# A change to a kernel

A Trainium2 kernel in raw Bass. Each change is traced through the code before it is run; then its result is given, and at the end why.

## The inputs

From the reference program:

~~~python
kernel_name = 'mk_decoder_preln_d1_seqx_r4_f0c10a'
~~~

The reference program's inputs, by name, type and shape:

~~~text
x: float32 [8, 256, 512]
ctx_2048: float32 [8, 256, 512]
mask_BxS2_if1: int32 [8, 256]
L0_attn_w_qkv: float32 [1536, 512]
L0_attn_w_swiglu: float32 [4096, 512]
L0_attn_w_out: float32 [512, 2048]
L0_xattn_w_q: float32 [512, 512]
L0_xattn_w_k: float32 [128, 512]
L0_xattn_w_v: float32 [128, 512]
L0_xattn_w_o: float32 [512, 512]
L0_xattn_b_o: float32 [512]
L0_ffn_gate_w: float32 [8, 512]
L0_ffn_w1: float32 [8, 256, 512]
L0_ffn_w2: float32 [8, 512, 256]
L0_ffn_w3: float32 [8, 256, 512]
L0_ffn_ws1: float32 [256, 512]
L0_ffn_ws2: float32 [512, 256]
L0_ffn_ws3: float32 [256, 512]
~~~

## The kernel

This version passes the check below. Parts that the changes do not touch are left out, as marked.

~~~python
from contextlib import ExitStack
import concourse.bass as bass
from concourse import mybir
from concourse.alu_op_type import AluOpType as ALU
ACT = mybir.ActivationFunctionType
AX = mybir.AxisListType
F32 = mybir.dt.float32
F32R = mybir.dt.float32r
U32 = mybir.dt.uint32
I32 = mybir.dt.int32
P = 128
D = 512
KB = D // P
BATCH, SEQ = 8, 256
TPB = SEQ // P
TILES = BATCH * TPB
DFF = 2048
GROUP = 256
JB = GROUP // P
MLP_GROUPS = DFF // GROUP
EXPERTS = 8
# ... lines 22 to 27 stand in the diff
UNITS = 3 * KVG
LN_EPS = 1e-5
RMS_EPS = 1.1920929e-07
MASKED = -1e37
SLOT_QKV, SLOT_MLP, SLOT_X = 0, 2, 2 + MLP_GROUPS
SLOT_O = SLOT_X + 1
SLOT_MOE = SLOT_X + 2
SLOTS = SLOT_MOE + 1 + EXPERTS
def after(eng, sem, value):
    if not (isinstance(value, int) and value <= 0):
        eng.wait_ge(sem, value)
# ... lines 39 to 42 left out
    if name[0] == "n":
        return "own" if name[1] == "0" else "out"
    return "out" if name[:2] in ("oT", "wo") else "in"
ORDER = list(PIECES.values())
PIECE_BANKS = 2
IN_BANK = [len(ORDER[k::PIECE_BANKS]) for k in range(PIECE_BANKS)]
# ... lines 49 to 54 stand in the diff
        return 4 * quad + r, range(4), 0
    j, part = divmod(r - 4, 2)
    return 4 * quad + j, range(2 * part, 2 * part + 2), 1
QUAD_ENDS = (3, 11, 15, 23)
def hold(eng, sem, value, settled):
    eng.wait_ge(sem, value)
    eng.sem_inc(settled, 1)
class Chain:
    def __init__(self, eng, sem, base=0, per=None, settled=None):
        self.eng, self.sem, self.base, self.n, self.per, self.settled = eng, sem, base, 0, per, settled
    def mark(self, ins):
        self.n += 1
        ins.then_inc(self.sem, 1)
        return self.n
    def wait(self, n):
        self.eng.wait_ge(self.sem, self.base + n)
        if self.settled is not None:
            self.eng.sem_inc(self.settled, 1)
    def link(self, ins):
        self.wait(self.mark(ins))
    def done(self):
        assert self.per is None or self.n == self.per, (self.n, self.per)
def decoder_layer(nc: bass.Bass, x, weights, ctx_t, mask, out):
    with ExitStack() as es:
        start = (nc.sbuf_base + 63) // 64 * 64
        place = [start]
        def at(name, shape, dt, off=None):
            size = 4
            for n in shape[1:]:
                size *= n
            if off is None:
                off = place[0]
                place[0] += (size + 31) // 32 * 32
            assert off + size <= nc.sbuf_usable_end, (name, off + size)
            return nc.alloc_sbuf_tensor_at(name, shape, dt, offset=off)
        acc = at("acc", [P, TILES, D], F32)
        feat_at = place[0]
        feat = at("feat", [P, 2, KB, BATCH * SEQ], F32R)
        wsplit = at("wsplit", [P, 2, 2, SLOT], F32R)
        raw0_at = place[0]
        wraw = at("wraw", [P, 2, SLOT], F32)
        raw1_at = raw0_at + 4 * SLOT
        ident = at("ident", [P, P], F32)
# ... lines 98 to 104 stand in the diff
        iota8 = at("iota8", [P, EXPERTS], F32)
        comb = at("comb", [P, TILES, EXPERTS], F32)
        stats = at("stats", [P, TPB, 6], F32)
        mv = at("mv", [P, TPB, 2], F32)
        ln = at("ln", [P, TPB, 8], F32)
        rq = at("rq", [P, 8], F32)
        sums = at("sums", [P, 4], F32)
# ... lines 112 to 126 stand in the diff
        sg = at("sg", [P, JB, CHUNK], F32)
        mlp_end = place[0]
        hd = at("hd", [P, TPC, D], F32)
        gl = at("gl", [P, 8, TPC, EXPERTS], F32)
        gs = at("gs", [P, 4, TPC], F32)
        gi = at("gi", [P, TPC, EXPERTS], U32)
        region(temp_at)
        q4 = at("q4", [P, HEADS, 4, HD], F32)
        v32 = at("v32", [P, 2, TPB, KVG, 2 * HD], F32)
# ... lines 136 to 159 left out
        assert place[0] <= feat_at + 65536
        ps = es.enter_context(nc.psum_tensor("ps", [P, 8, 512], F32))
        names = set()
        def sem(name):
            assert name not in names
            names.add(name)
            return es.enter_context(nc.semaphore(name))
        raw_loaded = [sem(f"raw_loaded{p}") for p in range(2)]
        w_ready = [sem(f"w_ready{p}") for p in range(2)]
        w_free = [sem(f"w_free{p}") for p in range(2)]
        pool_self = sem("pool_self")
# ... lines 171 to 181 stand in the diff
            "S", "mx", "P", "PT_ps", "O", "o_raw", "n_ps", "rden")}
        piece_read = [sem(f"c_piece_read{k}") for k in range(PIECE_BANKS)]
        PT_read = [sem(f"c_PT_read{k}") for k in range(2)]
        d = {n: sem("d_" + n) for n in (
            "iota", "stats", "rstd", "h", "hT_ps", "hT_hi", "hT", "dve", "pool", "logit", "copied", "shifted", "ex")}
        mlp = [{n: sem(f"mlp{i}_{n}") for n in ("up", "silu", "m", "hi", "lo", "down", "acc")} for i in range(2)]
        stored = sem("stored")
        block = es.enter_context(nc.Block())
        def slot_block(p, part, at_, n):
            return wsplit[:, p, part, at_:at_ + n]
        @block.sync
        def _(sp):
# ... lines 194 to 203 stand in the diff
            n = SLOT_X // 2
            for p in range(2):
                sp.wait_ge(w_ready[p], n)
                sp.dma_start(wraw[:, p, :], weights[2 * n + p]).then_inc(raw_loaded[p], 16)
            sp.wait_ge(w_ready[0], SLOT_X // 2 + 1)
            for b in range(BATCH):
                after(sp, c["ctx_s"], b)
                sp.dma_start(ctx_raw[:, :, :], ctx_t[b]).then_inc(c["ctx"], 16)
                after(sp, c["mask"], b)
                sp.dma_start(msk_i[:, :], mask[b:b + 1].broadcast_to([P, SEQ])).then_inc(c["mask_i"], 16)
            sp.wait_ge(c["ctx_s"], BATCH)
            sp.wait_ge(c["mask"], BATCH)
            k, n = piece_turn("k4T1", BATCH - 2)
            sp.wait_ge(piece_read[k], n + 1)
            sp.dma_start(wraw[:, 0, :], weights[SLOT_MOE]).then_inc(raw_loaded[0], 16)
            k, n = piece_turn("oT1", BATCH)
            sp.wait_ge(piece_read[k], n + 1)
            sp.dma_start(wraw[:, 1, :], weights[SLOT_MOE + 1]).then_inc(raw_loaded[1], 16)
# ... lines 222 to 228 left out
            for ch in range(CHUNKS):
                sp.wait_ge(mlp[1]["acc"], total - 4 * (CHUNKS - 1 - ch))
                t = slice(ch * TPC, (ch + 1) * TPC)
                sp.dma_start(out_v[:, t, :], acc[:, t, :]).then_inc(stored, 16)
            sp.wait_ge(stored, 16 * CHUNKS)
        @block.gpsimd
        def _(pool):
            nc.gpsimd.memset(half_neg[:, :], -0.5).then_inc(consts, 1)
            nc.gpsimd.memset(tri_f[:, :], 1.0).then_inc(pool_self, 1)
            nc.gpsimd.memset(ident[:, :], 0.0).then_inc(pool_self, 1)
            nc.gpsimd.memset(causal[:, :], 0.0).then_inc(pool_self, 1)
            pool.wait_ge(pool_self, 3)
            nc.gpsimd.affine_select(out=ident[:, :], in_=ident[:, :], compare_op=ALU.not_equal, fill=1.0,
                                    base=0, pattern=[[-1, P]], channel_multiplier=1).then_inc(consts, 1)
            nc.gpsimd.affine_select(out=tri_f[:, 0:P], in_=tri_f[:, 0:P], compare_op=ALU.is_ge, fill=0.0,
                                    base=0, pattern=[[1, P]], channel_multiplier=-1).then_inc(pool_self, 1)
            nc.gpsimd.affine_select(out=causal[:, P:SEQ], in_=causal[:, P:SEQ], compare_op=ALU.is_ge, fill=MASKED,
                                    base=0, pattern=[[-1, P]], channel_multiplier=1).then_inc(consts, 1)
            nc.gpsimd.iota(iota8[:, :], pattern=[[1, EXPERTS]], base=0, channel_multiplier=0,
# ... lines 248 to 319 stand in the diff
            PER_C = 4 + 2 + 2
            def ctx_split(b, ch):
                hold(pool, c["ctx"], 16 * b + 16, pool_held)
                if not isinstance(b, int) or b >= 1:
                    hold(pool, c["kv_ps"], b, pool_held)
                ch.link(nc.gpsimd.tensor_copy(ctx_s[:, 0, :, :], ctx_raw[:, :, :]))
                ch.link(nc.gpsimd.tensor_tensor(out=ctx_s[:, 1, :, :], in0=ctx_raw[:, :, :], in1=ctx_s[:, 0, :, :], op=ALU.subtract))
                pool.sem_inc(c["ctx_s"], 1)
            def batch_c(b, last):
                ch = Chain(pool, c["pool"], b * PER_C + 2, PER_C, pool_held)
                hold(pool, c["stats"], b + 1, pool_held)
# ... lines 331 to 333 left out
                pool.sem_inc(c["rstd"], 1)
# ... lines 335 to 360 left out
        def three(pe, out_, w_hi, w_lo, m_hi, m_lo, first, last):
            nc.tensor.matmul(out_, w_hi, m_hi, start=first, stop=False)
            nc.tensor.matmul(out_, w_lo, m_hi, start=False, stop=False)
            return nc.tensor.matmul(out_, w_hi, m_lo, start=False, stop=last)
        def mlp_pe(pe, s_, groups, slot0, input_ready):
# ... lines 366 to 368 left out
            def up(s, par, ch, first_of_group, wait_n, static0):
                if first_of_group:
                    pe.wait_ge(w_ready[par], wait_n)
                for j in range(JB):
# ... lines 373 to 376 left out
                    for kind in range(2):
                        for k in range(KB):
                            o = ((kind * JB + j) * KB + k) * P
                            mm = three(pe, ps[:, 2 * j + kind, :], slot_block(par, 0, o, P), slot_block(par, 1, o, P),
                                       feat[:, 0, k, ch * CHUNK:(ch + 1) * CHUNK], feat[:, 1, k, ch * CHUNK:(ch + 1) * CHUNK],
                                       k == 0, k == KB - 1)
                    mm.then_inc(s_["up"], 1)
            def down(s, par, ch, static0):
                sp_ = ch % 2
                pe.wait_ge(s_["lo"], JB * s + JB)
                for t in range(TPC):
                    if not static0:
                        pe.wait_ge(s_["acc"], TPC * s + t - 3)
                    for j in range(JB):
                        o = 2 * JB * KB * P + j * D
                        mm = three(pe, ps[:, 4 + t, :], m_s[:, sp_, 0, j, t * P:(t + 1) * P], m_s[:, sp_, 1, j, t * P:(t + 1) * P],
                                   slot_block(par, 0, o, D), slot_block(par, 1, o, D), j == 0, j == JB - 1)
                    mm.then_inc(s_["down"], 1)
                if ch == CHUNKS - 1:
                    pe.sem_inc(w_free[par], 1) if False else None
# ... lines 397 to 453 stand in the diff
                def pair(s, r, g_static, n_expr, parity, last):
                    pass
                par0 = slot0 % 2
                n0 = slot0 // 2
                def steps(s0, count, slot_half, par_first, last, ch0=0):
                    for g in range(count):
                        par = (par_first + g) % 2
                        for ch in range(ch0, CHUNKS):
                            s = s0 + (g * CHUNKS + ch - ch0)
                            final = last and g == count - 1 and ch == CHUNKS - 1
# ... lines 464 to 484 left out
            def piece(name, b, sides):
# ... lines 486 to 516 left out
                elif name[:3] == "q4T":
                    tt, r = int(name[3]), int(name[4])
                    pe.wait_ge(c["q4"], 2 * (b + 1) + tt + 1)
                    for i in range(4):
                        n = 4 * r + i
                        tr = nc.tensor.transpose(bank[:, i * P:(i + 1) * P], q4[:, 2 * n:2 * n + 2, :, :].rearrange("t h r d -> t (h r d)"),
                                                 ident[:, :])
                    tr.then_inc(c["q4T_ps"], 1)
                elif name[:1] == "q":
                    ready(f"hT{tt}")
                    for kb in range(KB):
                        mm = three(pe, bank, hTc[:, tt, 0, kb, :], hTc[:, tt, 1, kb, :],
                                   slot_block(0, 0, kb * D, D), slot_block(0, 1, kb * D, D), kb == 0, kb == KB - 1)
                    mm.then_inc(c["q_ps"], 1)
                elif name[0] == "n":
                    n = 4 * (b - int(name[1])) + 2 * int(name[1]) + tt
                    pe.wait_ge(c["o_raw"], n + 1)
                    for i in range(4):
                        tr = nc.tensor.transpose(bank[:, i * P:(i + 1) * P], o_raw[:, tt, i * P:(i + 1) * P], ident[:, :])
                    tr.then_inc(c["n_ps"], 1)
                elif name[:2] == "oT":
                    ready("n11")
                    for kb in range(KB):
                        tr = nc.tensor.transpose(bank[:, kb * P:(kb + 1) * P], o_tok[par(b, 1)][:, tt, kb * P:(kb + 1) * P], ident[:, :])
                    tr.then_inc(c["oT_ps"], 1)
# ... lines 542 to 549 stand in the diff
                    mm.then_inc(c["wo_ps"], 1)
            parity_now = [0]
            def par(b, back):
                return (parity_now[0] + back) % 2
            def scores(b, u):
                v, heads, tile = unit_of(u)
                after(pe, c["mx"], UNITS * b + u - 1)
                rows = slice(64 * (v % 2), 64 * (v % 2) + 64)
                w = P * (tile + 1)
                for n, i in enumerate(heads):
                    mm = nc.tensor.matmul(ps[:, u % 2, n * w:(n + 1) * w], q4T[rows, par(b, 0), 4 * (v // 2) + i, tile * P:(tile + 1) * P],
                                          k4T[rows, par(b, 0), v // 2, 0:w], start=True, stop=True)
                mm.then_inc(c["S"], 1)
            def probs_t(b, u):
                pe.wait_ge(c["P"], UNITS * b + u + 1)
                after(pe, PT_read[u % 2], UNITS // 2 * b + u // 2)
                for i in range(4):
                    tr = nc.tensor.transpose(ps[:, 2 + u % 2, i * P:(i + 1) * P], sc[:, u % 4, i * P:(i + 1) * P], ident[:, :])
# ... lines 568 to 649 left out
            pe.sem_inc(w_free[1], 1)
# ... lines 651 to 655 left out
        def mlp_act(act, s_):
            def act_step(s, ch, static0):
                for j in range(JB):
                    act.wait_ge(s_["up"], JB * s + j + 1)
                    nc.scalar.activation(sg[:, j, :], ps[:, 2 * j + 1, :], ACT.Silu).then_inc(s_["silu"], 1)
                    act.wait_ge(s_["m"], JB * s + j + 1)
                    if not (isinstance(s, int) and s < 2):
                        act.wait_ge(s_["down"], TPC * s - TPC)
                    nc.scalar.copy(m_s[:, ch % 2, 0, j, :], m_f[:, j, :]).then_inc(s_["hi"], 1)
# ... lines 665 to 708 stand in the diff
                step(s, s % CHUNKS, s == 0)
            with act.Fori(1, MLP_GROUPS // 2) as i:
                for r in range(2 * CHUNKS):
                    step(i * (2 * CHUNKS) + r, r % CHUNKS, False)
            def piece(name, b, pb):
                k, n = piece_turn(name, b)
                bank = ps[:, 6 + k, :]
                if name[:3] == "k4T":
                    t = int(name[3])
                    act.wait_ge(c["k4T_ps"], 2 * (b + 1) + t + 1)
                    nc.scalar.copy(k4T[:, pb, :, t * P:(t + 1) * P], bank.rearrange("p (k n) -> p k n", k=PAIRS)).then_inc(piece_read[k], 1)
                elif name[:3] == "q4T":
                    t, r = int(name[3]), int(name[4])
                    act.wait_ge(c["q4T_ps"], 8 * (b + 1) + 4 * t + r + 1)
                    nc.scalar.copy(q4T[:, pb, 4 * r:4 * r + 4, t * P:(t + 1) * P], bank.rearrange("p (k n) -> p k n", k=4)).then_inc(piece_read[k], 1)
            def exps(b, u):
# ... lines 725 to 727 left out
                for n in range(len(heads)):
                    cols = sc[:, u % 4, n * w:(n + 1) * w]
                    ins = nc.scalar.activation(cols, cols, ACT.Exp, bias=mxs[:, u % 4, n:n + 1], scale=-1.0)
# ... lines 731 to 783 left out
        def mlp_dve(dve, s_, scale_of):
# ... lines 785 to 789 left out
                nc.vector.tensor_tensor(m_s[:, ch % 2, 1, j, :], m_f[:, j, :], m_s[:, ch % 2, 0, j, :], ALU.subtract).then_inc(s_["lo"], 1)
# ... lines 791 to 793 left out
                    nc.vector.tensor_tensor(acc[:, tile, :], ps[:, 4 + t, :], acc[:, tile, :], ALU.add).then_inc(s_["acc"], 1)
# ... lines 795 to 801 left out
            def steps(s0, groups, last, expert, ch0=0):
                for g in range(groups):
                    for ch in range(ch0, CHUNKS):
# ... lines 805 to 807 left out
                        if not (isinstance(s, int) and s < CHUNKS):
                            dve.wait_ge(s_["acc"], TPC * s + TPC - TPC * CHUNKS)
                        for t in range(TPC):
                            tile = ch * TPC + t
                            scale = None
                            if expert is not None:
                                e = expert + g
                                scale = comb[:, tile, e:e + 1] if isinstance(e, int) else comb[:, tile, bass.ds(e, 1)]
                            sums_(s, t, tile, scale)
# ... lines 817 to 827 stand in the diff
                for t in range(TPB):
                    ch.mark(nc.vector.bn_stats(stats[:, t, :], accs(b, t)))
                hold(dve, ch.sem, ch.base + ch.n, dve_held)
                for t in range(TPB):
                    ins = nc.vector.bn_aggr(mv[:, t, :], stats[:, t, :])
# ... lines 833 to 889 stand in the diff
            with dve.Fori(1, MLP_GROUPS // 2 - 1) as i:
                steps(i * (2 * CHUNKS), 2, False, None)
            steps((MLP_GROUPS // 2 - 1) * 2 * CHUNKS, 2, True, None)
            dve.wait_ge(mlp[0]["acc"], TPC * CHUNKS * MLP_GROUPS)
# ... lines 894 to 900 stand in the diff
            def masks(b, pb):
                dve.wait_ge(c["mask_i"], 16 * b + 16)
                nc.vector.tensor_scalar(pad[:, :], msk_i[:, :], 0.0, MASKED, ALU.is_equal, ALU.mult).then_inc(c["pad"], 1)
                dve.wait_ge(c["pad"], b + 1)
                nc.vector.tensor_tensor(msk[:, pb, 0, :], pad[:, 0:P], causal[:, P:SEQ], ALU.add)
                nc.vector.tensor_tensor(msk[:, pb, 1:3, :].rearrange("p a n -> p (a n)"), pad[:, :],
                                        causal[:, :], ALU.add).then_inc(c["mask"], 1)
            def norm_c(b, t):
                nc.vector.bn_stats(stats[:, t, :], accs(b, t)).then_inc(c["dve"], 1)
                hold(dve, c["dve"], 4 * b + 2 * t + 1, dve_held)
                nc.vector.bn_aggr(mv[:, t, :], stats[:, t, :]).then_inc(c["dve"], 1)
                dve.wait_ge(c["dve"], 4 * b + 2 * t + 2)
                if t == TPB - 1:
                    dve.sem_inc(c["stats"], 1)
            def h_c(b, t):
                dve.wait_ge(c["rstd"], b + 1)
                after(dve, c["hT_ps"], 2 * b + t)
                nc.vector.tensor_scalar(hc[:, :], accs(b, t), mv[:, t, 0:1], ln[:, t, 0:1], ALU.subtract, ALU.mult).then_inc(c["h"], 1)
            def piece(name, b, pb):
                k, n = piece_turn(name, b)
                bank = ps[:, 6 + k, :]
# ... lines 922 to 938 left out
                    tile, which, i = (hTc, "hT", b + 1) if name[0] == "h" else (oT, "oT", b - 1)
# ... lines 940 to 1025 left out
                dve.sem_inc(d["stats"], 1)
# ... lines 1027 to 1071 left out
                    nc.vector.tensor_tensor(acc[:, tile, :], ps[:, 4 + t, :], acc[:, tile, :], ALU.add).then_inc(mlp[1]["acc"], 1)
# ... lines 1073 to 1084 left out
    cols = []
# ... lines 1086 to 1089 left out
    return np.concatenate(cols, axis=1)
# ... lines 1091 to 1095 left out
    qkv = f["L0_attn_w_qkv"]
# ... lines 1097 to 1126 left out
~~~

## The check

Each version is built for the chip and then run in the instruction-level simulator with its race detector on. The run must end, and the outputs must be finite and agree with the reference within bounds. A version can fail by a data race, a semaphore race, a deadlock, NaN or inf, wrong values, a read of memory that it has not written, or a refusal by the build. The simulator fills memory that was never written with NaN and refuses most reads of bytes that still belong to an earlier tile. The race detector takes semaphore waits and drains, with what follows from them, as order. Queue order serves between TensorE's matmuls and transposes, except in the row-tile case below; on another engine it does not order a compute instruction's write after an earlier compute instruction's read, whatever the distance. It also counts as data races, when nothing orders them, two engines on one PSUM bank and 32-partition quadrant, reads included; two matmuls from different row tiles of one tiling mode into one bank and quadrant; and two Pool instructions in which different Q7 cores both read or both write the same 16 partitions, the cores being counted from each operand's start partition. A wait on an engine's compute instruction covers its earlier compute instructions. Most reads of SBUF or PSUM bytes last written under another tensor's name are refused, padding included.

## Change 1, to the kernel above

~~~diff
--- before.py
+++ after.py
@@ -22,6 +22,7 @@
 CHUNK = 512
 CHUNKS = BATCH * SEQ // CHUNK
 TPC = CHUNK // P
+PIECE_A = 1024
 SLOT = (2 * JB * KB + JB * KB) * P
 HEADS, KVG, HD = 32, 8, 16
 PAIRS = KVG // 2
@@ -49,6 +50,8 @@
 def piece_turn(name, b):
     at = ORDER.index(name)
     return at % PIECE_BANKS, IN_BANK[at % PIECE_BANKS] * (b + 1) + at // PIECE_BANKS
+def place_a(b_parity, tt):
+    return b_parity if tt == 0 else 2
 def unit_of(u):
     quad, r = divmod(u, UNITS // 2)
     if r < 4:
@@ -98,7 +101,6 @@
         tri = at("tri", [P, 2 * P], F32R)
         causal = at("causal", [P, SEQ], F32)
         half_neg = at("half_neg", [P, 4], F32)
-        ones_row = at("ones_row", [1, P], F32R)
         stats_d = at("stats_d", [P, TPC, 6], F32)
         mv_d = at("mv_d", [P, TPC, 2], F32)
         ln_d = at("ln_d", [P, TPC, 2], F32)
@@ -112,15 +114,18 @@
         temp_at = place[0]
         def region(first):
             place[0] = first
-        ha = at("ha", [P, D], F32)
-        hTa = at("hTa", [P, 2, KB, P], F32R)
-        e_q = at("e_q", [P, TPB, D], F32)
-        w_k = at("w_k", [P, D], F32)
-        wv_f = at("wv_f", [P, D], F32)
-        wv_s = at("wv_s", [P, TPB, 2, 2, D], F32R)
+        hTa = at("hTa", [P, 2, 2, KB, P], F32R)
+        wv_s = at("wv_s", [P, 3, 2, 2, D], F32R)
         wce = at("wce", [P, 2 * SEQ], F32)
         tri_f = at("tri_f", [P, 2 * P], F32, off=place[0])
         den = at("den", [P, 2 * SEQ], F32)
+        region(feat_at)
+        qkv_raw = at("qkv_raw", [P, 2 * SLOT], F32)
+        region(raw1_at)
+        ha = at("ha", [P, D], F32)
+        e_q = at("e_q", [P, 3, D], F32)
+        w_k = at("w_k", [P, D], F32)
+        wv_f = at("wv_f", [P, D], F32)
         region(temp_at)
         m_s = at("m_s", [P, 2, 2, JB, CHUNK], F32R)
         m_f = at("m_f", [P, JB, CHUNK], F32)
@@ -171,11 +176,12 @@
         pool_held = sem("pool_held")
         dve_held = sem("dve_held")
         consts = sem("consts")
+        piece_loaded = [sem(f"a_piece_loaded{n}") for n in range(2 * SLOT // PIECE_A)]
         x_first = sem("x_first")
         x_rest = sem("x_rest")
         a = {n: sem("a_" + n) for n in (
             "stats", "rstd", "h", "acc", "hT_ps", "hT_hi", "hT", "q", "k", "v", "ssq", "rms", "e", "w",
-            "wv", "split", "pool", "dve", "scan", "wce", "den", "y", "yhi", "yT")}
+            "w_hi", "wv", "wv_hi", "split", "w_hi_piece", "w_piece", "w_sum", "rec", "pool", "dve", "scan", "wce", "den", "y", "yhi", "yT")}
         c = {n: sem("c_" + n) for n in (
             "ones", "ctx", "ctx_s", "mask_i", "pad", "mask", "dve", "pool", "stats", "rstd", "h", "hT_ps", "hT_hi",
             "kv_ps", "kv_hi", "k4T_ps", "q_ps", "q_hi", "q4", "q4T_ps", "oT_ps", "oT_hi", "wo_ps",
@@ -194,10 +200,15 @@
             x_v = x.rearrange("(t p) d -> p t d", p=P)
             out_v = out.rearrange("(t p) d -> p t d", p=P)
             sp.dma_start(acc[:, 0:TPB, :], x_v[:, 0:TPB, :]).then_inc(x_first, 16)
-            for s in range(2):
-                sp.dma_start(wraw[:, s, :], weights[s]).then_inc(raw_loaded[s], 16)
+            for n in range(2 * SLOT // PIECE_A):
+                s, at_ = divmod(n * PIECE_A, SLOT)
+                sp.dma_start(qkv_raw[:, n * PIECE_A:(n + 1) * PIECE_A], weights[s, :, at_:at_ + PIECE_A]).then_inc(piece_loaded[n], 16)
             sp.dma_start(acc[:, TPB:TILES, :], x_v[:, TPB:TILES, :]).then_inc(x_rest, 16)
-            with sp.Fori(1, SLOT_X // 2) as n:
+            sp.dma_start(wraw[:, 0, :], weights[2]).then_inc(raw_loaded[0], 16)
+            sp.wait_ge(a["split"], TILES)
+            sp.wait_ge(a["scan"], 2 * BATCH)
+            sp.dma_start(wraw[:, 1, :], weights[3]).then_inc(raw_loaded[1], 16)
+            with sp.Fori(2, SLOT_X // 2) as n:
                 for p in range(2):
                     sp.wait_ge(w_ready[p], n)
                     sp.dma_start(wraw[:, p, :], weights[bass.ds(2 * n + p, 1)].rearrange("s p n -> (s p) n")).then_inc(raw_loaded[p], 16)
@@ -248,72 +259,78 @@
                            allow_small_or_imprecise_dtypes=True).then_inc(d["iota"], 1)
             pool.wait_ge(pool_self, 4)
             nc.gpsimd.tensor_copy(tri[:, :], tri_f[:, :]).then_inc(consts, 1)
-            nc.gpsimd.tensor_copy(ones_row[:, :], tri_f[0:1, P:2 * P]).then_inc(consts, 1)
             split_count = [0]
             split_self = sem("split_self")
             def split(p, n, base):
-                hold(pool, raw_loaded[p], 16 * n + 16, pool_held)
+                hold(pool, raw_loaded[p], 16 * n, pool_held)
                 if not isinstance(n, int) or n >= 1:
                     hold(pool, w_free[p], n, pool_held)
                 nc.gpsimd.tensor_copy(wsplit[:, p, 0, :], wraw[:, p, :]).then_inc(split_self, 1)
                 hold(pool, split_self, base + 1, pool_held)
                 nc.gpsimd.tensor_tensor(out=wsplit[:, p, 1, :], in0=wraw[:, p, :], in1=wsplit[:, p, 0, :],
                                         op=ALU.subtract).then_inc(w_ready[p], 1)
-            split(1, 0, 0)
-            PER_A = 2 * 11
+            NORM_OPS, RMS_OPS = 10, 5
+            PER_A = NORM_OPS + TPB * RMS_OPS
             def rstd_a(b, ch):
                 hold(pool, a["stats"], b + 1, pool_held)
-                for t in range(TPB):
-                    m, v = mv[:, t, 0:1], mv[:, t, 1:2]
-                    L = [ln[:, t, i:i + 1] for i in range(8)]
-                    ch.link(nc.gpsimd.tensor_scalar(L[4], v, 1.0, LN_EPS, ALU.mult, ALU.add))
-                    ch.link(nc.gpsimd.tensor_tensor(out=L[0], in0=L[4], in1=half_neg[:, 0:1], op=ALU.pow))
-                    ch.link(nc.gpsimd.tensor_tensor(out=L[5], in0=v, in1=L[0], op=ALU.mult))
-                    ch.link(nc.gpsimd.tensor_tensor(out=L[5], in0=L[5], in1=L[0], op=ALU.mult))
-                    ch.link(nc.gpsimd.tensor_scalar(L[5], L[5], 1.0, RMS_EPS, ALU.mult, ALU.add))
-                    ch.link(nc.gpsimd.tensor_tensor(out=L[6], in0=L[5], in1=half_neg[:, 0:1], op=ALU.pow))
-                    ch.link(nc.gpsimd.tensor_tensor(out=L[1], in0=L[6], in1=L[0], op=ALU.mult))
-                    ch.link(nc.gpsimd.tensor_scalar(L[2], L[0], 1.0, 1.0, ALU.mult, ALU.add))
-                    ch.link(nc.gpsimd.tensor_tensor(out=L[7], in0=m, in1=L[0], op=ALU.mult))
-                    ch.link(nc.gpsimd.tensor_scalar(L[3], L[7], -1.0, 0.0, ALU.mult, ALU.add))
-                    ins = nc.gpsimd.tensor_scalar(L[4], L[3], 1.0, 0.0, ALU.mult, ALU.add)
-                    ch.mark(ins)
+                m, v = mv[:, :, 0:1], mv[:, :, 1:2]
+                L = [ln[:, :, i:i + 1] for i in range(8)]
+                minus_half = half_neg[:, 0:TPB].rearrange("p (t o) -> p t o", o=1)
+                def scaled(out_, in_, mul, add):
+                    ch.mark(nc.gpsimd.tensor_scalar(out_, in_, mul, add, ALU.mult, ALU.add))
+                def both(out_, in0, in1, op):
+                    ch.mark(nc.gpsimd.tensor_tensor(out=out_, in0=in0, in1=in1, op=op))
+                scaled(L[4], v, 1.0, LN_EPS)
+                ch.wait(ch.n)
+                both(L[0], L[4], minus_half, ALU.pow)
+                ch.wait(ch.n)
+                both(L[5], v, L[0], ALU.mult)
+                both(L[7], m, L[0], ALU.mult)
+                scaled(L[2], L[0], 1.0, 1.0)
+                ch.wait(ch.n)
+                both(L[5], L[5], L[0], ALU.mult)
+                scaled(L[3], L[7], -1.0, 0.0)
+                ch.wait(ch.n)
+                scaled(L[5], L[5], 1.0, RMS_EPS)
+                ch.wait(ch.n)
+                both(L[6], L[5], minus_half, ALU.pow)
+                ch.wait(ch.n)
+                both(L[1], L[6], L[0], ALU.mult)
                 ch.wait(ch.n)
                 pool.sem_inc(a["rstd"], 1)
-            PER_T = 14
-            def rms_and_split(b, tt, ch):
-                t = 2 * b + tt
-                for i in range(2):
-                    hold(pool, a["ssq"], 2 * t + i + 1, pool_held)
-                    ch.link(nc.gpsimd.tensor_scalar(rq[:, 2 + i:3 + i], sums[:, i:i + 1], 1.0 / D, RMS_EPS, ALU.mult, ALU.add))
-                    ch.link(nc.gpsimd.tensor_tensor(out=rq[:, 4 + i:5 + i], in0=rq[:, 2 + i:3 + i], in1=half_neg[:, 0:1], op=ALU.pow))
-                    ch.link(nc.gpsimd.tensor_scalar(rq[:, i:i + 1], rq[:, 4 + i:5 + i], [-1.0, 1.0][i], 0.0, ALU.mult, ALU.add))
-                    pool.sem_inc(a["rms"], 1)
-                if not isinstance(b, int) or b >= 1:
-                    hold(pool, a["scan"], 2 * b, pool_held)
-                hold(pool, a["w"], t + 1, pool_held)
-                ch.link(nc.gpsimd.tensor_copy(wv_s[:, tt, 0, 0, :], w_k[:, :]))
-                ch.link(nc.gpsimd.tensor_tensor(out=wv_s[:, tt, 0, 1, :], in0=w_k[:, :], in1=wv_s[:, tt, 0, 0, :], op=ALU.subtract))
-                hold(pool, a["wv"], t + 1, pool_held)
-                ch.link(nc.gpsimd.tensor_copy(wv_s[:, tt, 1, 0, :], wv_f[:, :]))
-                ch.link(nc.gpsimd.tensor_tensor(out=wv_s[:, tt, 1, 1, :], in0=wv_f[:, :], in1=wv_s[:, tt, 1, 0, :], op=ALU.subtract))
-                pool.sem_inc(a["split"], 1)
-            def batch_a(b, last):
-                per = PER_A + 2 * 10
-                ch = Chain(pool, a["pool"], b * per + PER_A, None, pool_held)
+            def rms(t, i, ch):
+                hold(pool, a["ssq"], 2 * t + i + 1, pool_held)
+                ch.link(nc.gpsimd.tensor_scalar(rq[:, 2 + i:3 + i], sums[:, i:i + 1], 1.0 / D, RMS_EPS, ALU.mult, ALU.add))
+                ch.link(nc.gpsimd.tensor_tensor(out=rq[:, i + 4 * (1 - i):i + 4 * (1 - i) + 1], in0=rq[:, 2 + i:3 + i], in1=half_neg[:, 0:1], op=ALU.pow))
+                if i == 0:
+                    ch.link(nc.gpsimd.tensor_scalar(rq[:, 0:1], rq[:, 4:5], -1.0, 0.0, ALU.mult, ALU.add))
+                pool.sem_inc(a["rms"], 1)
+            def batch_a(b, pb, last):
+                ch = Chain(pool, a["pool"], b * PER_A + NORM_OPS, None, pool_held)
                 for tt in range(TPB):
-                    rms_and_split(b, tt, ch)
+                    t = 2 * b + tt
+                    rms(t, 0, ch)
+                    if tt == 0 and not last:
+                        rstd_a(b + 1, ch)
+                    rms(t, 1, ch)
+                    at_ = place_a(pb, tt)
+                    hold(pool, a["w_hi"], t + 1, pool_held)
+                    nc.gpsimd.tensor_tensor(out=wv_s[:, at_, 0, 1, :], in0=w_k[:, :], in1=wv_s[:, at_, 0, 0, :], op=ALU.subtract)
+                    hold(pool, a["wv_hi"], t + 1, pool_held)
+                    nc.gpsimd.tensor_tensor(out=wv_s[:, at_, 1, 1, :], in0=wv_f[:, :], in1=wv_s[:, at_, 1, 0, :],
+                                            op=ALU.subtract).then_inc(a["split"], 1)
                 if not last:
-                    rstd_a(b + 1, ch)
-                    assert ch.n == per, ch.n
-            rstd_a(0, Chain(pool, a["pool"], 0))
-            with pool.Fori(0, BATCH - 1) as b:
-                batch_a(b, False)
-            batch_a(BATCH - 1, True)
+                    assert ch.n == PER_A, ch.n
+            rstd_a(0, Chain(pool, a["pool"], 0, None, pool_held))
+            batch_a(0, 0, False)
+            with pool.Fori(0, BATCH // 2 - 1) as i:
+                for r in range(2):
+                    batch_a(2 * i + (1 + r), (1 + r) % 2, False)
+            batch_a(BATCH - 1, (BATCH - 1) % 2, True)
             with pool.Fori(0, SLOT_X // 2 - 1) as n:
-                split(0, n + 1, 2 * n + 1)
-                split(1, n + 1, 2 * n + 2)
-            base = 1 + 2 * (SLOT_X // 2 - 1)
+                split(0, n + 1, 2 * n)
+                split(1, n + 1, 2 * n + 1)
+            base = 2 * (SLOT_X // 2 - 1)
             split(0, SLOT_X // 2, base)
             split(1, SLOT_X // 2, base + 1)
             base += 2
@@ -397,57 +414,73 @@
             return up, down
         @block.tensor
         def _(pe):
-            pe.wait_ge(consts, 5)
-            def qkv(b, tt):
+            pe.wait_ge(consts, 4)
+            def transposes(b, tt):
+                pe.wait_ge(a["h"], 2 * b + tt + 1)
+                for k in range(KB):
+                    tr = nc.tensor.transpose(ps[:, 7 * tt, k * P:(k + 1) * P], ha[:, k * P:(k + 1) * P], ident[:, :])
+                tr.then_inc(a["hT_ps"], 1)
+            def project(b, tt, i):
                 t = 2 * b + tt
-                hb = 0 if tt == 0 else 7
-                pe.wait_ge(a["h"], t + 1)
+                name, freed = (("q", "e"), ("k", "w_hi"), ("v", "wv"))[i]
+                if i == 0:
+                    pe.wait_ge(a["hT"], t + 1)
+                after(pe, a[freed], t)
                 for k in range(KB):
-                    tr = nc.tensor.transpose(ps[:, hb, k * P:(k + 1) * P], ha[:, k * P:(k + 1) * P], ident[:, :])
-                tr.then_inc(a["hT_ps"], 1)
-                pe.wait_ge(a["hT"], t + 1)
-                for i, (name, freed) in enumerate((("q", "e"), ("k", "w"), ("v", "wv"))):
-                    if not isinstance(b, int) or b + tt >= 1:
-                        pe.wait_ge(a[freed], t)
-                    for k in range(KB):
-                        col = (i * KB + k) * D
-                        p, o = col // SLOT, col % SLOT
-                        mm = three(pe, ps[:, 1 + i, :], hTa[:, 0, k, :], hTa[:, 1, k, :],
-                                   slot_block(p, 0, o, D), slot_block(p, 1, o, D), k == 0, k == KB - 1)
-                    mm.then_inc(a[name], 1)
-            def scan(b, half):
+                    col = (i * KB + k) * D
+                    p, o = col // SLOT, col % SLOT
+                    if isinstance(b, int) and t == 0:
+                        pe.wait_ge(a["w_piece"], col // PIECE_A + 1)
+                    mm = three(pe, ps[:, 1 + i, :], hTa[:, tt, 0, k, :], hTa[:, tt, 1, k, :],
+                               slot_block(p, 0, o, D), slot_block(p, 1, o, D), k == 0, k == KB - 1)
+                mm.then_inc(a[name], 1)
+            def scan(b, pb, half):
                 s = 2 * b + half
                 if half == 0:
                     pe.wait_ge(a["split"], 2 * b + 2)
-                if not (isinstance(b, int) and b == 0 and half == 0):
-                    pe.wait_ge(a["y"], s)
-                for bank, kind in ((4, 1), (5, 0)):
+                    pe.wait_ge(a["e"], 2 * b + 2)
+                after(pe, a["y"], s)
+                at0, at1 = place_a(pb, 0), place_a(pb, 1)
+                for bank, kind in ((5, 0), (4, 1)):
                     for i in range(2):
                         blk = slice((2 * half + i) * P, (2 * half + i + 1) * P)
                         o = ps[:, bank, i * SEQ:(i + 1) * SEQ]
-                        nc.tensor.matmul(o, wv_s[:, 0, kind, 0, blk], tri[:, :], start=True, stop=False)
-                        nc.tensor.matmul(o, wv_s[:, 0, kind, 1, blk], tri[:, :], start=False, stop=False)
+                        nc.tensor.matmul(o, wv_s[:, at0, kind, 0, blk], tri[:, :], start=True, stop=False)
+                        nc.tensor.matmul(o, wv_s[:, at0, kind, 1, blk], tri[:, :], start=False, stop=False)
                         o1 = ps[:, bank, i * SEQ + P:(i + 1) * SEQ]
-                        nc.tensor.matmul(o1, wv_s[:, 1, kind, 0, blk], tri[:, 0:P], start=False, stop=False)
-                        nc.tensor.matmul(o1, wv_s[:, 1, kind, 1, blk], tri[:, 0:P], start=False, stop=True)
+                        nc.tensor.matmul(o1, wv_s[:, at1, kind, 0, blk], tri[:, 0:P], start=False, stop=False)
+                        mm = nc.tensor.matmul(o1, wv_s[:, at1, kind, 1, blk], tri[:, 0:P], start=False, stop=True)
+                    if kind == 0:
+                        mm.then_inc(a["w_sum"], 1)
                 for i in range(2):
                     blk = slice((2 * half + i) * P, (2 * half + i + 1) * P)
                     for tt in range(TPB):
-                        tr = nc.tensor.transpose(ps[:, 6, i * SEQ + tt * P:i * SEQ + (tt + 1) * P], e_q[:, tt, blk], ident[:, :])
+                        tr = nc.tensor.transpose(ps[:, 6, i * SEQ + tt * P:i * SEQ + (tt + 1) * P], e_q[:, place_a(pb, tt), blk], ident[:, :])
                 tr.then_inc(a["scan"], 1)
-            pe.wait_ge(w_ready[0], 1)
-            pe.wait_ge(w_ready[1], 1)
-            qkv(0, 0)
-            qkv(0, 1)
-            with pe.Fori(0, BATCH - 1) as b:
-                scan(b, 0)
-                scan(b, 1)
-                qkv(b + 1, 0)
-                qkv(b + 1, 1)
+            def batch_a(b, pb, first, last):
+                project(b, 0, 0)
+                project(b, 0, 1)
+                transposes(b, 1)
+                if not first:
+                    scan(b - 1, 1 - pb, 0)
+                project(b, 0, 2)
+                project(b, 1, 0)
+                if not last:
+                    transposes(b + 1, 0)
+                if not first:
+                    scan(b - 1, 1 - pb, 1)
+                project(b, 1, 1)
+                project(b, 1, 2)
+            transposes(0, 0)
+            batch_a(0, 0, True, False)
+            with pe.Fori(0, BATCH // 2 - 1) as i:
+                for r in range(2):
+                    batch_a(2 * i + (1 + r), (1 + r) % 2, False, False)
+            batch_a(BATCH - 1, (BATCH - 1) % 2, False, True)
             pe.sem_inc(w_free[0], 1)
             pe.sem_inc(w_free[1], 1)
-            scan(BATCH - 1, 0)
-            scan(BATCH - 1, 1)
+            for half in range(2):
+                scan(BATCH - 1, (BATCH - 1) % 2, half)
             def run_mlp(s_, groups, slot0, before_up):
                 up, down = mlp_pe(pe, s_, groups, slot0, None)
                 last_group = groups - 1
@@ -542,8 +575,8 @@
                 else:
                     ready(f"oT{tt}")
                     bo = KB * (D + EXPERTS)
-                    nc.tensor.matmul(bank, ones_row[:, :], wsplit[0:1, 1, 0, bo:bo + D], start=True, stop=False)
-                    nc.tensor.matmul(bank, ones_row[:, :], wsplit[0:1, 1, 1, bo:bo + D], start=False, stop=False)
+                    nc.tensor.matmul(bank, tri[0:1, P:2 * P], wsplit[0:1, 1, 0, bo:bo + D], start=True, stop=False)
+                    nc.tensor.matmul(bank, tri[0:1, P:2 * P], wsplit[0:1, 1, 1, bo:bo + D], start=False, stop=False)
                     for kb in range(KB):
                         mm = three(pe, bank, oT[:, tt, 0, kb, :], oT[:, tt, 1, kb, :],
                                    slot_block(1, 0, kb * D, D), slot_block(1, 1, kb * D, D), False, kb == KB - 1)
@@ -665,44 +698,73 @@
             return act_step
         @block.scalar
         def _(act):
-            def tile_a(b, tt):
+            def hT_hi(b, tt):
                 t = 2 * b + tt
-                hb = 0 if tt == 0 else 7
                 act.wait_ge(a["hT_ps"], t + 1)
-                if not isinstance(b, int) or b + tt >= 1:
-                    act.wait_ge(a["v"], t)
-                nc.scalar.copy(hTa[:, 0, :, :], ps[:, hb, :]).then_inc(a["hT_hi"], 1)
-                act.wait_ge(a["q"], t + 1)
-                if (not isinstance(b, int)) or b >= 1:
-                    act.wait_ge(a["scan"], 2 * b)
-                nc.scalar.activation(e_q[:, tt, :], ps[:, 1, :], ACT.Square, accum_out=sums[:, 0:1]).then_inc(a["ssq"], 1)
+                after(act, a["v"], t - 1)
+                nc.scalar.copy(hTa[:, tt, 0, :, :], ps[:, 7 * tt, :]).then_inc(a["hT_hi"], 1)
+            def squares(b, pb, tt, i, out_):
+                t = 2 * b + tt
+                act.wait_ge(a[("q", "k")[i]], t + 1)
+                nc.scalar.activation(out_, ps[:, 1 + i, :], ACT.Square, accum_out=sums[:, i:i + 1]).then_inc(a["ssq"], 1)
+            def exp_q(b, pb, tt):
+                t = 2 * b + tt
+                after(act, a["scan"], 2 * b - 2 if tt == 0 else 2 * b)
+                squares(b, pb, tt, 0, e_q[:, place_a(pb, tt), :])
                 act.wait_ge(a["rms"], 2 * t + 1)
-                nc.scalar.activation(e_q[:, tt, :], ps[:, 1, :], ACT.Exp, scale=rq[:, 0:1]).then_inc(a["e"], 1)
-                act.wait_ge(a["k"], t + 1)
-                if not isinstance(b, int) or b + tt >= 1:
-                    act.wait_ge(a["split"], t)
-                nc.scalar.activation(w_k[:, :], ps[:, 2, :], ACT.Square, accum_out=sums[:, 1:2]).then_inc(a["ssq"], 1)
+                nc.scalar.activation(e_q[:, place_a(pb, tt), :], ps[:, 1, :], ACT.Exp, scale=rq[:, 0:1]).then_inc(a["e"], 1)
+            def exp_k(b, pb, tt, between=None):
+                t = 2 * b + tt
+                after(act, a["split"], t)
+                squares(b, pb, tt, 1, w_k[:, :])
+                if between:
+                    between()
                 act.wait_ge(a["rms"], 2 * t + 2)
                 nc.scalar.activation(w_k[:, :], ps[:, 2, :], ACT.Exp, scale=rq[:, 1:2]).then_inc(a["w"], 1)
-            def scan_a(b, half):
+                act.wait_ge(a["w"], t + 1)
+                nc.scalar.activation(wv_s[:, place_a(pb, tt), 0, 0, :], w_k[:, :], ACT.Copy).then_inc(a["w_hi"], 1)
+            def wv_hi(b, pb, tt):
+                act.wait_ge(a["wv"], 2 * b + tt + 1)
+                nc.scalar.copy(wv_s[:, place_a(pb, tt), 1, 0, :], wv_f[:, :]).then_inc(a["wv_hi"], 1)
+            def w_cum(b, half):
                 s = 2 * b + half
-                act.wait_ge(a["scan"], s + 1)
-                if not (isinstance(b, int) and b == 0 and half == 0):
-                    act.wait_ge(a["den"], s)
+                act.wait_ge(a["w_sum"], s + 1)
+                after(act, a["den"], s)
                 nc.scalar.activation(wce[:, :], ps[:, 5, :], ACT.Copy, bias=1e-6).then_inc(a["wce"], 1)
-                act.wait_ge(a["y"], s + 1)
-                dst = feat[:, 0, 2 * half:2 * half + 2, bass.ds(b * SEQ, SEQ)] if not isinstance(b, int) else \
-                    feat[:, 0, 2 * half:2 * half + 2, b * SEQ:(b + 1) * SEQ]
-                nc.scalar.copy(dst, den[:, :].rearrange("p (k n) -> p k n", k=2)).then_inc(a["yhi"], 1)
-            tile_a(0, 0)
-            tile_a(0, 1)
-            with act.Fori(0, BATCH - 1) as b:
-                scan_a(b, 0)
-                scan_a(b, 1)
-                tile_a(b + 1, 0)
-                tile_a(b + 1, 1)
-            scan_a(BATCH - 1, 0)
-            scan_a(BATCH - 1, 1)
+            def y_hi(b, half):
+                act.wait_ge(a["y"], 2 * b + half + 1)
+                cols = slice(b * SEQ, (b + 1) * SEQ) if isinstance(b, int) else bass.ds(b * SEQ, SEQ)
+                nc.scalar.copy(feat[:, 0, 2 * half:2 * half + 2, cols], den[:, :].rearrange("p (k n) -> p k n", k=2)).then_inc(a["yhi"], 1)
+            def batch_a(b, pb, first, last):
+                exp_q(b, pb, 0)
+                hT_hi(b, 1)
+                exp_k(b, pb, 0, None if first else lambda: w_cum(b - 1, 0))
+                if not first:
+                    y_hi(b - 1, 0)
+                wv_hi(b, pb, 0)
+                if not last:
+                    hT_hi(b + 1, 0)
+                exp_q(b, pb, 1)
+                if not first:
+                    w_cum(b - 1, 1)
+                exp_k(b, pb, 1)
+                if not first:
+                    y_hi(b - 1, 1)
+                wv_hi(b, pb, 1)
+            for n in range(2 * SLOT // PIECE_A):
+                s, at_ = divmod(n * PIECE_A, SLOT)
+                if n == 2:
+                    hT_hi(0, 0)
+                act.wait_ge(piece_loaded[n], 16)
+                nc.scalar.copy(wsplit[:, s, 0, at_:at_ + PIECE_A], qkv_raw[:, n * PIECE_A:(n + 1) * PIECE_A]).then_inc(a["w_hi_piece"], 1)
+            batch_a(0, 0, True, False)
+            with act.Fori(0, BATCH // 2 - 1) as i:
+                for r in range(2):
+                    batch_a(2 * i + (1 + r), (1 + r) % 2, False, False)
+            batch_a(BATCH - 1, (BATCH - 1) % 2, False, True)
+            for half in range(2):
+                w_cum(BATCH - 1, half)
+                y_hi(BATCH - 1, half)
             act.wait_ge(a["yT"], 2 * BATCH)
             step = mlp_act(act, mlp[0])
             for s in range(2 * CHUNKS):
@@ -817,11 +879,6 @@
             return head, steps
         @block.vector
         def _(dve):
-            dve.wait_ge(raw_loaded[0], 16)
-            ch0 = Chain(dve, a["dve"], 0)
-            ch0.link(nc.vector.tensor_copy(wsplit[:, 0, 0, :], wraw[:, 0, :]))
-            nc.vector.tensor_tensor(wsplit[:, 0, 1, :], wraw[:, 0, :], wsplit[:, 0, 0, :], ALU.subtract).then_inc(w_ready[0], 1)
-            DVE0 = 1
             def accs(b, tt):
                 return acc[:, 2 * b + tt, :] if isinstance(b, int) else acc[:, bass.ds(2 * b + tt, 1), :].rearrange("p o d -> p (o d)")
             def norm_stats(b, s_, ch):
@@ -833,57 +890,85 @@
                     ch.mark(ins)
                 ch.wait(ch.n)
                 dve.sem_inc(s_, 1)
-            def norm_a(b, ch):
-                norm_stats(b, a["stats"], ch)
+            def h_a(b, tt):
+                after(dve, a["hT_ps"], 2 * b + tt)
                 dve.wait_ge(a["rstd"], b + 1)
-            def tile_a(b, tt, ch):
+                nc.vector.tensor_scalar(ha[:, :], accs(b, tt), mv[:, tt, 0:1], ln[:, tt, 1:2], ALU.subtract, ALU.mult).then_inc(a["h"], 1)
+            def residual_a(b):
+                dve.wait_ge(a["h"], 2 * b + TPB)
+                for tt in range(TPB):
+                    nc.vector.tensor_scalar(accs(b, tt), accs(b, tt), ln[:, tt, 2:3], ln[:, tt, 3:4], ALU.mult, ALU.add).then_inc(a["acc"], 1)
+            def hT_lo(b, tt):
+                dve.wait_ge(a["hT_hi"], 2 * b + tt + 1)
+                hi, lo = (hTa[:, tt, part, :, :].rearrange("p k n -> p (k n)") for part in range(2))
+                nc.vector.tensor_tensor(lo, ps[:, 7 * tt, :], hi, ALU.subtract).then_inc(a["hT"], 1)
+            def w_times_v(b, tt):
                 t = 2 * b + tt
-                first = isinstance(b, int) and b + tt == 0
-                if not first:
-                    dve.wait_ge(a["hT_ps"], t)
-                nc.vector.tensor_scalar(ha[:, :], accs(b, tt), mv[:, tt, 0:1], ln[:, tt, 1:2], ALU.subtract, ALU.mult).then_inc(a["h"], 1)
-                dve.wait_ge(a["h"], t + 1)
-                nc.vector.tensor_scalar(accs(b, tt), accs(b, tt), ln[:, tt, 2:3], ln[:, tt, 3:4], ALU.mult, ALU.add).then_inc(a["acc"], 1)
-                hb = 0 if tt == 0 else 7
-                dve.wait_ge(a["hT_hi"], t + 1)
-                nc.vector.tensor_tensor(hTa[:, 1, :, :].rearrange("p k n -> p (k n)"), ps[:, hb, :],
-                                        hTa[:, 0, :, :].rearrange("p k n -> p (k n)"), ALU.subtract).then_inc(a["hT"], 1)
                 dve.wait_ge(a["v"], t + 1)
                 dve.wait_ge(a["w"], t + 1)
-                if not first:
-                    dve.wait_ge(a["split"], t)
+                after(dve, a["split"], t)
                 nc.vector.tensor_tensor(wv_f[:, :], ps[:, 3, :], w_k[:, :], ALU.mult).then_inc(a["wv"], 1)
-            def scan_a(b, half):
+            def y_a(b, half):
                 s = 2 * b + half
+                dve.wait_ge(a["scan"], s + 1)
                 dve.wait_ge(a["wce"], s + 1)
-                if not (isinstance(b, int) and b == 0 and half == 0):
-                    dve.wait_ge(a["yT"], s)
+                after(dve, a["yT"], s)
                 nc.vector.scalar_tensor_tensor(out=den[:, :], in0=ps[:, 6, :], scalar=1.0, in1=wce[:, :], op0=ALU.add,
                                                op1=ALU.mult).then_inc(a["den"], 1)
                 dve.wait_ge(a["den"], s + 1)
-                nc.vector.reciprocal(den[:, :], den[:, :]).then_inc(rec_done, 1)
-                dve.wait_ge(rec_done, s + 1)
+                nc.vector.reciprocal(den[:, :], den[:, :]).then_inc(a["rec"], 1)
+                dve.wait_ge(a["rec"], s + 1)
                 nc.vector.tensor_tensor(den[:, :], ps[:, 4, :], den[:, :], ALU.mult).then_inc(a["y"], 1)
-                dve.wait_ge(a["yhi"], s + 1)
+            def y_lo(b, half):
+                dve.wait_ge(a["yhi"], 2 * b + half + 1)
                 cols = slice(b * SEQ, (b + 1) * SEQ) if isinstance(b, int) else bass.ds(b * SEQ, SEQ)
                 nc.vector.tensor_tensor(feat[:, 1, 2 * half:2 * half + 2, cols], den[:, :].rearrange("p (k n) -> p k n", k=2),
                                         feat[:, 0, 2 * half:2 * half + 2, cols], ALU.subtract).then_inc(a["yT"], 1)
-            rec_done = sem("a_rec")
+            def batch_a(b, first, last):
+                residual_a(b)
+                if not last:
+                    norm_stats(b + 1, a["stats"], Chain(dve, a["dve"], 4 * b + 4))
+                hT_lo(b, 1)
+                if not first:
+                    y_a(b - 1, 0)
+                if not last:
+                    h_a(b + 1, 0)
+                w_times_v(b, 0)
+                if not last:
+                    hT_lo(b + 1, 0)
+                if not first:
+                    y_lo(b - 1, 0)
+                if not last:
+                    h_a(b + 1, 1)
+                if not first:
+                    y_a(b - 1, 1)
+                w_times_v(b, 1)
+                if not first:
+                    y_lo(b - 1, 1)
             dve.wait_ge(x_first, 16)
-            norm_a(0, Chain(dve, a["dve"], DVE0))
-            tile_a(0, 0, None)
-            tile_a(0, 1, None)
-            dve.wait_ge(x_rest, 16)
-            with dve.Fori(0, BATCH - 1) as b:
-                norm_a(b + 1, Chain(dve, a["dve"], b * 4 + (DVE0 + 4)))
-                scan_a(b, 0)
-                scan_a(b, 1)
-                tile_a(b + 1, 0, None)
-                tile_a(b + 1, 1, None)
-            scan_a(BATCH - 1, 0)
-            scan_a(BATCH - 1, 1)
-            dve.wait_ge(a["yT"], 2 * BATCH)
-            dve.wait_ge(a["acc"], TILES)
+            norm_stats(0, a["stats"], Chain(dve, a["dve"], 0))
+            for n in range(2 * SLOT // PIECE_A):
+                s, at_ = divmod(n * PIECE_A, SLOT)
+                if n == 1:
+                    h_a(0, 0)
+                if n == 2:
+                    hT_lo(0, 0)
+                    h_a(0, 1)
+                    dve.wait_ge(x_rest, 16)
+                dve.wait_ge(a["w_hi_piece"], n + 1)
+                nc.vector.tensor_tensor(wsplit[:, s, 1, at_:at_ + PIECE_A], qkv_raw[:, n * PIECE_A:(n + 1) * PIECE_A],
+                                        wsplit[:, s, 0, at_:at_ + PIECE_A], ALU.subtract).then_inc(a["w_piece"], 1)
+            dve.wait_ge(a["w_piece"], 2 * SLOT // PIECE_A)
+            dve.sem_inc(w_ready[0], 1)
+            dve.sem_inc(w_ready[1], 1)
+            batch_a(0, True, False)
+            with dve.Fori(0, BATCH // 2 - 1) as i:
+                for r in range(2):
+                    batch_a(2 * i + (1 + r), False, False)
+            batch_a(BATCH - 1, False, True)
+            for half in range(2):
+                y_a(BATCH - 1, half)
+                y_lo(BATCH - 1, half)
             head, steps = mlp_dve(dve, mlp[0], None)
             head(0, 0)
             steps(0, 2, False, None)
@@ -894,7 +979,7 @@
             nc.vector.memset(v32[:, :, :, :, HD:2 * HD], 0.0).then_inc(c["ones"], 1)
             dve.wait_ge(c["ones"], 1)
             nc.vector.memset(v32[:, :, :, :, HD:HD + 1], 1.0).then_inc(c["ones"], 1)
-            dve.wait_ge(consts, 5)
+            dve.wait_ge(consts, 4)
             dve.wait_ge(w_ready[0], SLOT_X // 2 + 1)
             dve.wait_ge(w_ready[1], SLOT_X // 2 + 1)
             dve.wait_ge(c["ones"], 2)
~~~

### Trace

**Step 1, the hunks.**
- Constants: `PIECE_A = 1024`, and `place_a` (slot = parity for tt 0, slot 2 for tt 1).
- `ones_row` removed.
- Buffers: `hTa` doubled, `wv_s` has 3 slots, `e_q` has 3. `ha`, `e_q`, `w_k`, `wv_f` move to `raw1_at`; `qkv_raw` goes over `feat`.
- Semaphores: six `piece_loaded`, plus `w_hi`, `wv_hi`, `w_hi_piece`, `w_piece`, `w_sum`, `rec`.
- SP: six piece DMAs; `wraw` slot 0 loads at once, slot 1 after two waits; the loop starts at 2.
- Pool: `split` waits 16*n; rstd covers both tiles at once; the hi copies move away.
- PE: projections, transposes and scans of neighbouring batches are interleaved; the bias matmul uses `tri`.
- ACT and DVE: the same interleave, plus the weight split by pieces. DVE drops its waits on `yT` and `acc` before the MLP.

**Step 2, space.** SLOT = 24*128 = 3072. Fixed tensors: acc 32768, feat 65536, wsplit 49152, wraw 24576, sum 172032. Small ones: 512+1024+1024+32+96+32+32+32+512+64+32+64+32+32 = 3520. So `temp_at` is start+175552. The region takes hTa 8192, wv_s 24576, wce 2048, den 2048 = 36864, ending at start+212416. The Trainium skill gives about 208 KiB usable = 212992, which leaves about 576 bytes for `start` past the 16 KiB DMA scratch. `nc.sbuf_base` is not printed; the old end was start+210880. It fits if the base is at most about 576 bytes past the 16 KiB DMA scratch. This stays a small open risk.

**Step 3, overlays.** ha 2048 + e_q 6144 + w_k 2048 + wv_f 2048 = 12288 = 4*SLOT, exactly `wraw` slot 1. `qkv_raw` has 24576 bytes, inside part 0 of `feat`. Does `wraw[:, 1]` get overwritten early? SP waits `split` >= 16 (Pool's last reads of w_k and wv_f, which follow `w_hi` and `wv_hi`, hence the ACT and DVE reads) and `scan` >= 16 (the last PE reads of e_q, and earlier ones of ha). Every user is covered. The first `feat` write is ACT `y_hi`, after `y`, which DVE issues after waiting `w_piece` >= 6; that covers both engines' reads of `qkv_raw`. All of feat is rewritten by eight batches and two halves before the MLP reads it.

**Step 4, start.** ACT copies pieces 0 and 1, then `hT_hi(0, 0)` needs `hT_ps` 1, hence `h` 1. DVE issues `h_a(0, 0)` after piece 0, needing only `rstd` 1. DVE at n=2 needs `hT_hi` 1, which ACT gives before its piece 2. No cycle. PE waits `col // PIECE_A + 1`: q uses pieces 1-2, k 3-4, v 5-6. A 512-column block never crosses a piece or slot 3072. `h_a(0, 1)` reads only the `x_first` tiles, and `x_rest` is waited for before norm_stats(1).

**Step 5, weight counters.** weights[2] and [3] bring raw_loaded to 16 = 16*1; n=2,3,4 give 32, 48, 64 and n=5 gives 80, matching `split(p, 5)`. w_ready goes to 1 from DVE, then 2 after Pool's n=1; SP at n=2 waits for 2. Can the increments of two engines mix? Pool's first split needs w_free 1, and PE gives that after DVE products issued beyond `dve.sem_inc`. w_free is only a sequencer increment, but Pool has already waited `wv_hi` 16, so `v` 16 is complete. split_self: bases 0 to 7, then `base = 8`; the removed split took one.

**Step 6, Pool counts.** rstd marks: 1+1+3+2+1+1+1 = 10 = NORM_OPS. rms: 3+2 = 5 per tile, so 20 per batch, and batch b begins at 20b+10. Each read follows a `ch.wait`: L5*L0 after L5, L3 after L7, L6 after L5. Operands are [P,2,1] on both sides. The rq index is 4 for i=0 and 1 for i=1; the next overwrite waits for the following `ssq`, issued by ACT after the exp that read rq. half_neg's memset precedes those waited for by `pool_self` 3. consts are half_neg, ident, causal, tri = 4, as both printed waits now say.

**Step 7, norm data.** Does rstd_a(b+1) overwrite ln that `residual_a(b)` still reads? DVE issues the residual before the stats chain and its `ch.wait(ch.n)` covers it before `sem_inc(stats)`. The residual itself waits `h` 2b+2, so both reads of mv and acc are finished before mv or acc changes. Chain bases 0, 4, 8 match four marks each.

**Step 8, hTa and banks 0 and 7.** hT_hi(t) waits `v` >= t-1, so projection t-2, the last user of that half, has ended. Transposes of t write bank 7*tt after PE itself waited `hT` >= t-1, so ACT and DVE have read t-2. ha: h_a(t) waits `hT_ps` >= t. Banks 1, 2, 3 are freed by `e`, `w_hi`, `wv` >= t.

**Step 9, wv_s and e_q.** For tt 0, ACT waits scan >= 2b-2, so batch b-2, same parity, is finished. For tt 1 (slot 2), ACT waits scan >= 2b, so batch b-1 is finished. Pool's lo writes follow `w_hi` and `wv_hi` from ACT, which carry that order. w_k and wv_f are rewritten only after `split` >= t, which covers Pool and ACT; DVE's w_k read reaches it through wv and wv_hi. The Square then Exp into w_k is separated by `rms`.

**Step 10, middle trip b=3.** PE: q6, k6, transposes 7, scan(2,0), v6, q7, transposes 8, scan(2,1), k7, v7. scan(2,0) needs split 6, e 6, y 4, all from the previous trip. ACT w_cum(2,0) needs w_sum 5. DVE y_a needs scan 5, wce 5, yT 4. scan(2,1) needs y 5, produced before h_a(4,0). ACT hT_hi(4,0) needs hT_ps 9; PE needs h 9, whose DVE step needs hT_ps 8 and rstd 5. Pool makes rstd 5 right after rms of q6, before w_hi. DVE hT_lo(4,0) needs hT_hi 9, after wv_hi 7, whose product is already issued. ACT exp_q(3,1) needs scan 6; DVE y_a(2,1) needs wce 6. No cycle.

**Step 11, ends.** b=1..6 come from 2i+1 and 2i+2 with parities 1, 0; the last is 7 with parity 1, and scans use 1-pb. At i=0 the register waits are >= 0. Batch 7 skips forward work. Final scans need y 14 and 15, supplied in order.

**Step 12, scan banks.** `w_sum` follows both bank 5 groups; ACT then reads bank 5 while PE writes banks 4 and 6. The next half waits `y` >= s, after wce, den and the bank 4 read. den is rewritten after `yT`, which followed `yhi`. tri_f under den is read before consts 4.

**Step 13, into the MLP.** The removed DVE wait on `acc` is covered by later waits on its own `den`, `rec` and `yT`. ACT keeps `yT` >= 16 before writing sg and m_s. PE's wait before its first up is in left-out lines and is not touched. `tri[0:1, P:2 * P]` holds ones, since affine_select changes only 0:P, and it starts on the same partition as the bias row.

**Step 14, forecast.** No ordering, count or value fault was found. The riskiest new access is the DMA of weights[3] over ha, e_q, w_k and wv_f, closed by `sp.wait_ge(a["split"], TILES)` and `sp.wait_ge(a["scan"], 2 * BATCH)`. The remaining doubt is the 576-byte margin. A pass is expected.

Verdict before the run: it passes the check (chance of passing: 86 in 100).

### Result

The version passed the check.

## Why change 1 passed

A near version deadlocked:

~~~text
DeadlockException: Deadlock detected!
simulate(): machine quiescent with 29 timeline(s) still parked — deadlock:
  core 0 I-115: parked on SemWait { wait: SyncWait { sync_type: semaphore, id: 137, ant_name: Some("a_w_piece"), wait_mode: sem_ge_imm, wait_value: Some(3), wait_reg: None }, receive_overhead_ns: 0 }
  core 0 I-262: parked on SemWait { wait: SyncWait { sync_type: semaphore, id: 128, ant_name: Some("a_ssq"), wait_mode: sem_ge_imm, wait_value: Some(1), wait_reg: None }, receive_overhead_ns: 8 }
[cut]
~~~

From that version to this one:

~~~diff
--- before.py
+++ after.py
@@ -120,4 +120,6 @@
         tri_f = at("tri_f", [P, 2 * P], F32, off=place[0])
         den = at("den", [P, 2 * SEQ], F32)
+        region(feat_at)
+        qkv_raw = at("qkv_raw", [P, 2 * SLOT], F32)
         region(raw1_at)
         ha = at("ha", [P, D], F32)
@@ -201,7 +203,6 @@
             for n in range(2 * SLOT // PIECE_A):
                 s, at_ = divmod(n * PIECE_A, SLOT)
-                sp.dma_start(wraw[:, s, at_:at_ + PIECE_A], weights[s, :, at_:at_ + PIECE_A]).then_inc(piece_loaded[n], 16)
+                sp.dma_start(qkv_raw[:, n * PIECE_A:(n + 1) * PIECE_A], weights[s, :, at_:at_ + PIECE_A]).then_inc(piece_loaded[n], 16)
             sp.dma_start(acc[:, TPB:TILES, :], x_v[:, TPB:TILES, :]).then_inc(x_rest, 16)
-            sp.wait_ge(a["w_piece"], SLOT // PIECE_A)
             sp.dma_start(wraw[:, 0, :], weights[2]).then_inc(raw_loaded[0], 16)
             sp.wait_ge(a["split"], TILES)
@@ -751,9 +752,10 @@
                     y_hi(b - 1, 1)
                 wv_hi(b, pb, 1)
-            hT_hi(0, 0)
             for n in range(2 * SLOT // PIECE_A):
                 s, at_ = divmod(n * PIECE_A, SLOT)
+                if n == 2:
+                    hT_hi(0, 0)
                 act.wait_ge(piece_loaded[n], 16)
-                nc.scalar.copy(wsplit[:, s, 0, at_:at_ + PIECE_A], wraw[:, s, at_:at_ + PIECE_A]).then_inc(a["w_hi_piece"], 1)
+                nc.scalar.copy(wsplit[:, s, 0, at_:at_ + PIECE_A], qkv_raw[:, n * PIECE_A:(n + 1) * PIECE_A]).then_inc(a["w_hi_piece"], 1)
             batch_a(0, 0, True, False)
             with act.Fori(0, BATCH // 2 - 1) as i:
@@ -950,10 +952,10 @@
                 if n == 1:
                     h_a(0, 0)
+                if n == 2:
                     hT_lo(0, 0)
-                if n == 2:
                     h_a(0, 1)
                     dve.wait_ge(x_rest, 16)
                 dve.wait_ge(a["w_hi_piece"], n + 1)
-                nc.vector.tensor_tensor(wsplit[:, s, 1, at_:at_ + PIECE_A], wraw[:, s, at_:at_ + PIECE_A],
+                nc.vector.tensor_tensor(wsplit[:, s, 1, at_:at_ + PIECE_A], qkv_raw[:, n * PIECE_A:(n + 1) * PIECE_A],
                                         wsplit[:, s, 0, at_:at_ + PIECE_A], ALU.subtract).then_inc(a["w_piece"], 1)
             dve.wait_ge(a["w_piece"], 2 * SLOT // PIECE_A)
~~~

The place most easily broken is the start, where ACT splits weights and also copies out the first transpose. In the near version ACT calls `hT_hi(0, 0)` before its piece loop, so it waits for `hT_ps` 1. PE gives that only after `h` 1. DVE issues `h_a(0, 0)` at n=1, behind its n=0 wait for `w_hi_piece` 1, and ACT raises that only after `hT_hi(0, 0)`. That is a cycle of ACT, PE, DVE and ACT.

The message fits. I-115, waiting for `a_w_piece` 3, is likely SP at `sp.wait_ge(a["w_piece"], SLOT // PIECE_A)`, since 3072 // 1024 = 3. PE also has a wait for 3, but it first needs `hT` 1, which the cycle blocks. I-262, waiting for `a_ssq` 1, is likely Pool's first `rms`. Both are victims; the cycle's own waits are in the cut part.

Here `if n == 2:` before `hT_hi(0, 0)` lets ACT raise `w_hi_piece` to 2 first, with only the DMA waits. DVE then passes n=0 and issues `h_a(0, 0)`. The rule, from the code: waits on an in-order engine queue block every later increment on it.

The near version also loaded pieces into `wraw[:, 1]`, under `ha`, with no printed order against the `ha` write; `qkv_raw` avoids this (hazard not run).

On a chip. No chip run of this version is shown, and a pass in the simulator leaves that open.

The trace in hindsight. The forecast was right. Step 4 decided it: it places `hT_hi(0, 0)` after pieces 0 and 1 and `h_a(0, 0)` after piece 0, which is exactly the order the near version lacked. Step 3 closed the reuse of `wraw` slot 1 and of `feat`. Recounted: 3520 small bytes, an end at start+212416, 10 norm marks and 20 per batch, `raw_loaded` 80 at n=5, and `scan` and `split` at 16. The doubt of step 2 rested on the unprinted `nc.sbuf_base`; the build's acceptance settles it. Step 13 leaned on left-out PE lines for the wait before the first up.

To carry over. When a prologue is split into pieces across engines, walk each engine's queue from its first instruction: a wait placed before a loop must not depend on an increment made inside that loop. Check too that staging bytes do not lie under buffers that the overlapped work already writes.
